# A change to a kernel

A Trainium2 kernel in Tile for eight cores. Each change is traced through the code before it is run; then its result is given, and at the end why.

## The inputs

From the reference program:

~~~python
kernel_name = 'mk_adaln_d1_jaxref_r8_2fb08e'
~~~

The reference program's inputs, by name, type and shape, before any split over the cores:

~~~text
L0_attn_x: bfloat16 [8, 1024, 128]
L0_attn_enc_q: bfloat16 [8, 128, 16]
L0_attn_enc_v: bfloat16 [8, 128, 16]
L0_attn_metric_w1: bfloat16 [128, 64]
L0_attn_metric_b1: bfloat16 [64]
L0_attn_metric_w2: bfloat16 [64, 128]
L0_attn_metric_b2: bfloat16 [128]
L0_attn_base_metric: bfloat16 [8, 16]
L0_attn_hebb_U: bfloat16 [8, 16, 4]
L0_attn_hebb_V: bfloat16 [8, 4, 16]
L0_attn_decoder: bfloat16 [128, 128]
L0_ffn_Wr: bfloat16 [8, 128]
L0_ffn_A: bfloat16 [8, 64, 128]
L0_ffn_Bw: bfloat16 [8, 128, 64]
L0_c: bfloat16 [8, 128]
L0_wmod: bfloat16 [128, 768]
~~~

## The kernel

This version passes the check below. Parts that the changes do not touch are left out, as marked.

~~~python
from contextlib import ExitStack
import numpy as np
import concourse.bass as bass
from concourse import mybir
D = mybir.dt
A = mybir.AluOpType
F = mybir.ActivationFunctionType
X = mybir.AxisListType.X
NH, HD, T, DM = 8, 16, 1024, 128
BIG = 60000.0
SC = 0.25
CHUNKS = ((0, 1, 2), (3,))
def input_shard_spec():
    s = ("core_a", "core_b", "hbm")
    return {"L0_attn_x": (s, None, None), "L0_c": (s, None)}
def _tables():
    p = np.arange(128)
    cols, parts = {}, []
    off = 0
    def add(name, arr):
        nonlocal off
        arr = np.asarray(arr, dtype=np.float64)
        cols[name] = (off, arr.shape[1])
        parts.append(arr)
        off += arr.shape[1]
# ... lines 26 to 29 left out
    add("mask", np.tile(np.concatenate([prev, np.zeros((128, 32)), cur], 1), (1, 4)))
# ... lines 31 to 56 left out
def _layers():
    for p in (1, 2, 4, 8, 16):
        k = p
        while k >= 1:
            yield p, k
            k //= 2
def kernel(tc, ins, outs):
    nc = tc.nc
    V, S, G, P = nc.vector, nc.scalar, nc.gpsimd, nc.tensor
    f16, f32, bf = D.float16, D.float32, D.bfloat16
    out = outs[0]
    big, cols, sm = _tables()
    NB = big.shape[1]
    big_d = nc.inline_tensor(big)
    id_d = nc.inline_tensor(np.eye(128).astype(np.float16))
    sm_d = nc.inline_tensor(sm)
    x_d, c_d = ins["L0_attn_x"], ins["L0_c"]
    LNEXP = "natural_log_exp_and_others"
    with ExitStack() as es:
        sb = es.enter_context(tc.sbuf_pool(name="sb", bufs=1))
        pp = ExitStack()
        ps = pp.enter_context(tc.tile_pool(name="ps", bufs=8, space=bass.MemoryType.PSUM, reuse_waits="tile"))
        def bank(dt=f32, name="bk"):
            return ps.tile([128, 512 if dt == f32 else 1024], dt, name=name, tag="bk")
        def tl(shape, dt, name, **kw):
            return sb.tile(shape, dt, name=name, **kw)
        x8 = tl([128, 8, 128], bf, "x8")
        xa = x_d[0, :, :].rearrange("(b p) d -> p b d", p=128)
        nc.sync.dma_start(out=x8[:, 0:2, :], in_=xa[:, 0:2])
        ccol = tl([128, 1], bf, "ccol")
        nc.scalar.dma_start(out=ccol[:], in_=c_d[:, :].rearrange("a d -> d a"))
        nc.scalar.dma_start(out=x8[:, 2:4, :], in_=xa[:, 2:4])
        S.preload_act_table_set(LNEXP)
        ident_t = tl([128, 128], f16, "ident")
        nc.sync.dma_start(out=ident_t[:], in_=id_d[:, :])
        nc.sync.dma_start(out=x8[:, 4:6, :], in_=xa[:, 4:6])
        nc.sync.dma_start(out=x8[:, 6:8, :], in_=xa[:, 6:8])
        wmod = tl([128, 768], bf, "wmod")
        nc.sync.dma_start(out=wmod[:, 0:256], in_=ins["L0_wmod"][:, 0:256])
        wq = tl([128, NH, HD], bf, "wq")
        nc.sync.dma_start(out=wq[:], in_=ins["L0_attn_enc_q"][:, :, :].rearrange("h d e -> d h e"))
        cs = tl([128, 16], f32, "cs")
        nc.sync.dma_start(out=cs[:], in_=sm_d[:, :])
        nc.sync.dma_start(out=wmod[:, 256:768], in_=ins["L0_wmod"][:, 256:768])
        w1 = tl([128, 64], bf, "w1")
        nc.sync.dma_start(out=w1[:], in_=ins["L0_attn_metric_w1"][:, :])
        b1 = tl([64, 1], bf, "b1")
        nc.sync.dma_start(out=b1[:], in_=ins["L0_attn_metric_b1"][:].rearrange("(p o) -> p o", o=1))
        w2 = tl([64, 128], bf, "w2")
        nc.sync.dma_start(out=w2[:], in_=ins["L0_attn_metric_w2"][:, :])
        b2r = tl([1, 128], bf, "b2r")
        nc.sync.dma_start(out=b2r[:], in_=ins["L0_attn_metric_b2"][:].rearrange("(o n) -> o n", o=1))
        bmr = tl([1, NH, HD], bf, "bmr")
        nc.sync.dma_start(out=bmr[:], in_=ins["L0_attn_base_metric"][:, :].rearrange("(o h) e -> o h e", o=1))
        cb = tl([128, NB], f16, "cb")
        nc.sync.dma_start(out=cb[:], in_=big_d[:, :])
        wv = tl([128, NH, HD], bf, "wv")
        nc.sync.dma_start(out=wv[:], in_=ins["L0_attn_enc_v"][:, :, :].rearrange("h d e -> d h e"))
        dec = tl([128, 128], bf, "dec")
        nc.sync.dma_start(out=dec[:], in_=ins["L0_attn_decoder"][:, :])
        xb = tl([128, 8, 128], bf, "xb")
        nc.sync.dma_start(out=xb[:].rearrange("p (u k) d -> p u (k d)", k=2), in_=x_d[0, :, :].rearrange("(u p k) d -> p u (k d)", p=128, k=2))
        hu = tl([128, 4], bf, "hu")
        nc.sync.dma_start(out=hu[:], in_=ins["L0_attn_hebb_U"][:, :, :].rearrange("h d k -> (h d) k"))
        hv = tl([32, 16], bf, "hv")
        nc.sync.dma_start(out=hv[:], in_=ins["L0_attn_hebb_V"][:, :, :].rearrange("h k e -> (h k) e"))
        wr = tl([8, 128], bf, "wr")
        nc.sync.dma_start(out=wr[:], in_=ins["L0_ffn_Wr"][:, :])
        fa = tl([128, 4, 128], bf, "fa")
        nc.sync.dma_start(out=fa[:], in_=ins["L0_ffn_A"][:, :, :].rearrange("(j e) r h -> (e r) j h", j=4))
        fb = tl([128, 8, 64], bf, "fb")
        nc.sync.dma_start(out=fb[:], in_=ins["L0_ffn_Bw"][:, :, :].rearrange("e h r -> h e r"))
        def cst(name):
            o, n = cols[name]
            return cb[:, o:o + n]
        ident = ident_t[:]
        FT = tl([128, 8, 2, 4, 32], f16, "FT")
        wvec = tl([128, 1], f16, "wvec")
# ... lines 135 to 145 left out
        vp = tl([128, 32, NH, 32], f16, "vp")
        ET = mybir.EngineType
        b1f = tl([64, 1], f32, "b1f")
        b2s = tl([1, 128], f32, "b2s")
        bb = tl([1, 2, 128], f16, "bb")
# ... lines 151 to 162 left out
        st = tl([128, 8, 6], f32, "st")
        mv = tl([128, 8, 2], f32, "mv")
        lv = tl([128, 8], f32, "lv")
        rstd = tl([128, 8], f32, "rstd")
        xT = tl([128, 8, 128], bf, "xT")
        xn = tl([128, 8, 128], f16, "xn")
        hT = tl([128, 64 + T], f16, "hT")
        qt = tl([128, 8, 128], f16, "qt")
        qtm = tl([128, 4, 128], f16, "qtm")
        xc = tl([128, 8, 128], f16, "xc")
        modp = bank(name="modp")
        def bs(k):
            V.bn_stats(st[:, k, :], x8[:, k, :])
        def ba(k):
            V.bn_aggr(mv[:, k, :], st[:, k, :])
        def mkxn(E_, k):
            E_.tensor_scalar(xn[:, k, :], x8[:, k, :], mv[:, k, 0:1], rstd[:, k:k + 1], A.subtract, A.mult)
        G.tensor_copy(wvec[:, 0:1], cs[:, 3:4])
        G.tensor_copy(b1f[:], b1[:])
        G.tensor_scalar(b2s[:], bmr[:].rearrange("o h e -> o (h e)"), 10.0, None, A.mult)
        G.tensor_tensor(b2s[:], b2s[:], b2r[:], A.add)
        G.tensor_copy(bb[:, 0, :], b2s[:])
        bbi = G.tensor_tensor(bb[:, 1, :], b2s[:], bb[:, 0, :], A.subtract)
        warm = bank(name="warm")
        sbk = {}
        with tc.manual_schedule(engines={ET.DVE, ET.PE, ET.Activation, ET.Pool}):
            S.activation(ec[:], ccol[:], F.Exp, scale=-1.0)
            bs(0)
            bs(1)
            ba(0)
            V.tensor_scalar(ec[:], ec[:], 1.0, None, A.add)
            ba(1)
            V.reciprocal(ec[:], ec[:])
            V.tensor_scalar(cen[:], ident, -1.0 / 128, None, A.add)
            xps = []
            for hf in range(2):
                xp_ = bank(name="xp_")
                xps.append(xp_)
                for k in range(4 * hf, 4 * hf + 4):
                    P.matmul(xp_[:, 128 * (k % 4):128 * (k % 4) + 128], lhsT=x8[:, k, :], rhs=ident, start=True, stop=True)
                S.activation(xT[:, 4 * hf:4 * hf + 4, :], xp_[:].rearrange("p (k n) -> p k n", k=4), F.Copy)
                if hf == 0:
                    V.tensor_tensor(scol[:], ec[:], ccol[:], A.mult)
                    bs(2)
                    bs(3)
                    ba(2)
                    ba(3)
            for j in range(2):
                P.matmul(modp[:, j:j + 1], lhsT=wmod[:, 128 * j:128 * j + 128], rhs=scol[:], start=True, stop=True)
            bs(4)
            bs(5)
            V.tensor_scalar(m1[:, 0:1], modp[:, 1:2], 1.0, None, A.add)
            V.tensor_copy(mcol[:, 0:2], modp[:, 0:2])
            V.tensor_copy(sa16[:], modp[:, 0:1])
            V.tensor_scalar(wq1[:], wqf, ca1, None, A.mult)
            ba(4)
            ba(5)
            bs(6)
            wqp = bank(name="wqp")
            P.matmul(wqp[:, 0:128], lhsT=cen[:], rhs=wq1[:], start=True, stop=True)
            P.matmul(wqp[:, 128:256], lhsT=sa16[:].to_broadcast([128, 128]), rhs=wqf, start=True, stop=True)
            S.activation(wqc[:], wqp[:, 0:128], F.Copy)
            S.activation(qrow[:], wqp[:, 128:256], F.Copy)
            bs(7)
            ba(6)
            ba(7)
            S.activation(lv[:], mv[:, :, 1], F.Ln, bias=cs[:, 1:2])
            S.activation(rstd[:], lv[:], F.Exp, scale=-0.5)
            pts = []
            for j in range(2):
                pts.append(bank(name="pt"))
                for k in range(4):
                    P.matmul(pts[j][:, 128 * k:128 * k + 128], lhsT=xT[:, 4 * j + k, :], rhs=wqc[:], start=True, stop=True)
            for k in range(4):
                V.scalar_tensor_tensor(qt[:, k, :], pts[0][:, 128 * k:128 * k + 128], rstd[:, k:k + 1], qrow[:], A.mult, A.add)
                S.activation(qtm[:, k, :], pts[1][:, 128 * k:128 * k + 128], F.Copy, scale=rstd[:, 4 + k:5 + k])
            S.preload_act_table_set("gelu_and_others")
            V.tensor_scalar(qt[:, 0:4, :], qt[:, 0:4, :], 0.0, None, A.max)
            V.tensor_tensor(qt[:, 4:8, :], qtm[:], qrow[:].unsqueeze(1).to_broadcast([128, 4, 128]), A.add)
            V.tensor_scalar(qt[:, 4:8, :], qt[:, 4:8, :], 0.0, None, A.max)
            zp = bank(name="zp")
            for k in range(8):
                P.matmul(zp[:, 0:1], lhsT=qt[:, k, :], rhs=wvec[:], start=(k == 0), stop=(k == 7))
# ... lines 246 to 248 left out
            gel = tl([64, 1], f16, "gel")
            S.activation(gel[:], zp[0:64, 1:2], F.Gelu, bias=b1f[:])
            S.preload_act_table_set(LNEXP)
            mp = bank(name="mp")
            for j in range(2):
                P.matmul(mp[:, 0:128], lhsT=ones1[:], rhs=bb[:, j, :], start=(j == 0), stop=False)
            P.matmul(mp[:, 0:128], lhsT=gel[:].to_broadcast([64, 128]), rhs=w2[:], start=False, stop=True)
            for j in range(2, 6):
                P.matmul(modp[:, j:j + 1], lhsT=wmod[:, 128 * j:128 * j + 128], rhs=scol[:], start=True, stop=True)
            for k in range(3):
                mkxn(V, k)
            V.tensor_copy(mcol[:, 2:6], modp[:, 2:6])
            V.tensor_scalar(m1[:, 1:2], mcol[:, 4:5], 1.0, None, A.add)
            ua = tl([128, 128], f32, "ua")
            mps = tl([128, 128], f32, "mps")
            u0 = tl([128, 128], f32, "u0")
            V.tensor_copy(mps[:], mp[:, 0:128])
            V.scalar_tensor_tensor(ua[:], mps[:], -1.0, mps[:], A.mult, A.min)
            V.tensor_scalar(u0[:], mps[:], 0.1, 0.0, A.mult, A.max)
            S.activation(ua[:], ua[:], F.Exp, scale=0.1)
            S.activation(ua[:], ua[:], F.Ln, bias=1.0)
            V.tensor_tensor(ua[:], ua[:], u0[:], A.add)
            S.activation(ua[:], ua[:], F.Ln, scale=SC * SC)
            srow = tl([128, 128], f16, "srow")
            srow_ins = S.activation(srow[:], ua[:], F.Exp, scale=0.5)
            def vpz(g):
                G.memset(vp[:, g:g + 8].rearrange("p b h e -> p (b h e)").bitcast(f32), 0.0)
            vpz(0)
            for k in range(3, 8):
                mkxn(G, k)
            ub = tl([128, 8, 4], f16, "ub")
            G.tensor_tensor(ub[:], hu[:].unsqueeze(1).to_broadcast([128, 8, 4]), cst("m32").rearrange("p (h k) -> p h k", h=8), A.mult)
            g2 = mcol[:, 2:6:3]
            gsg = tl([128, 2], f32, "gsg")
            gab = tl([128, 2], f32, "gab")
# ... lines 284 to 290 left out
            G.tensor_tensor(gcol[:], gsg[:], gab[:], A.mult)
            cps = tl([128, 130], f16, "cps")
            G.tensor_scalar(cps[:, 0:128], cst("cent"), cb1, None, A.mult)
            G.tensor_copy(cps[:, 128:129], mcol[:, 3:4])
            for g in range(8, 32, 8):
                vpz(g)
            for k in range(8):
                G.tensor_scalar(xc[:, k, :], x8[:, k, :], mv[:, k, 0:1], None, A.subtract)
            for hq in range(4):
                sbk[0, hq] = bank(name="sp_")
                P.matmul(sbk[0, hq][:, 0:384], lhsT=ident, rhs=cst("mask"), start=True, stop=False, skip_group_check=True)
            for _ in range(8):
                P.matmul(warm[:], lhsT=ident, rhs=qt[:, 0:4, :].rearrange("p k n -> p (k n)"), start=True, stop=True)
# ... lines 304 to 310 left out
        def fmul(a, n):
            bs = slice(a, a + n)
            fq = FT[:, bs].rearrange("p b t q e -> p b (t q) e")
            V.tensor_tensor(fq[:, :, :, 0:16], qt[:, bs, :].rearrange("p b (h e) -> p b h e", e=16), srow[:].rearrange("p (h e) -> p h e", e=16).unsqueeze(1).to_broadcast([128, n, 8, 16]), A.mult)
            S.activation(sq[:, bs], fq[:, :, :, 0:16], F.Square)
        def fred(a, n):
            bs = slice(a, a + n)
            V.tensor_reduce(nn[:, bs], sq[:, bs], X, A.add)
        def fhl(j):
            js = slice(4 * j, 4 * j + 4)
            fq = FT[:, js].rearrange("p b t q e -> p b (t q) e")
            nb_ = nn[:, js].unsqueeze(3).to_broadcast([128, 4, 8, 2])
            V.tensor_copy(fq[:, :, :, 16:20:2], nb_)
            V.tensor_tensor(fq[:, :, :, 17:20:2], nb_, fq[:, :, :, 16:20:2], A.subtract)
        def ftr(u):
            fps[u] = [bank(f16, name="fp") for _ in range(2 if u == 0 else 1)]
            for f_ in fps[u]:
                for b in range(2):
                    for t in range(2):
                        P.transpose(f_[:, 256 * t + 128 * b:256 * t + 128 * b + 128], FT[:, 2 * u + b, t].rearrange("p q e -> p (q e)"), ident)
        def fev(u, kind):
            fv = fps[u][-1 if kind else 0][:, 0:512].rearrange("p (t n) -> p t n", t=2)
            o = 256 * u
            dst = lt[:, :, o:o + 256] if kind else ft[:, :, 64 + o:320 + o]
            sc_, bi_ = cs[:, 4 + 2 * kind:5 + 2 * kind], cs[:, 5 + 2 * kind:6 + 2 * kind]
            if u == 3 or (u == 0 and kind):
                S.activation(dst, fv, F.Identity, bias=bi_, scale=sc_)
            else:
                V.tensor_scalar(dst, fv, sc_, bi_, A.mult, A.add)
        R = [16 * len(c) for c in CHUNKS]
        K = [tl([128, 96, R[c]], f16, f"K{c}") for c in range(2)]
        EE = [tl([128, 96, R[c]], f16, f"EE{c}") for c in range(2)]
        nbuf = [[tl([128, 64, R[c]], f16, f"n{c}{i}") for i in range(2)] for c in range(2)]
        def layer(c, li, rs, src, dst, defer=False):
            ops = []
            def tt(o, a, b, op):
                ops.append(lambda: V.tensor_tensor(o, a, b, op))
            def cp(o, a):
                ops.append(lambda: V.tensor_copy(o, a))
            emit_layer(c, li, rs, src, dst, tt, cp)
            if not defer:
                for f in ops:
                    f()
            return ops
        def emit_layer(c, li, rs, src, dst, tt, cp):
            p, k = LAY[li]
            s_, d_ = src[:, 0:64, rs], dst[:, 0:64, rs]
            if k == p:
# ... lines 359 to 367 left out
            def fl(ap):
                if len(ap.shape) == 5:
                    return ap.rearrange("p b m k r -> p b m (k r)") if rs == slice(0, R[c]) else ap
                return ap.rearrange("p b k r -> p b (k r)") if rs == slice(0, R[c]) else ap
            for a_, b_, x_, y_ in prs:
                tt(fl(x_), fl(a_), fl(b_), A.min)
                tt(fl(y_), fl(a_), fl(b_), A.max)
            if k != p:
                n = 2 * p // k
                se = src[:, 0:64, :].rearrange("p (b n k) r -> p b n (k r)", n=n, k=k)
                de = dst[:, 0:64, :].rearrange("p (b n k) r -> p b n (k r)", n=n, k=k)
                cp(de[:, :, 0::n - 1], se[:, :, 0::n - 1])
        LAY = list(_layers())
        def kmin(c, rs):
            V.tensor_tensor(K[c][:, 0:32, rs], K[c][:, 0:32, rs], K[c][:, 64:96, rs], A.min)
        def scores(c, ul):
            u = CHUNKS[c][ul]
            bks = [sbk[u, hq] if (u, hq) in sbk else bank(name="sp_") for hq in range(4)]
            for hq in range(4):
                if (u, hq) in sbk:
                    continue
                P.matmul(bks[hq][:, 0:384], lhsT=ident, rhs=cst("mask"), start=True, stop=False, skip_group_check=True)
            for t in range(2):
                for bpl in range(2):
                    for s in range(4):
                        for hq in range(4):
                            pr = slice(32 * hq, 32 * hq + 32)
                            g = 8 * u + 4 * bpl + s
                            o = 96 * (2 * t + bpl)
                            P.matmul(bks[hq][32 * s:32 * s + 32, o:o + 96], lhsT=lt[pr, t, 32 * g:32 * g + 32], rhs=ft[pr, t, 32 * g:32 * g + 96], start=False, stop=True, skip_group_check=True)
            return bks
        def sevac(c, ul, bks, hqs, E_):
            rs = slice(16 * ul, 16 * ul + 16)
            kv = K[c][:, :, rs].rearrange("p c (b t q) -> p q t b c", t=2, q=4)
            for hq in hqs:
                src = bks[hq][:, 0:384].rearrange("p (t b c) -> p t b c", t=2, b=2)
                if E_ is S:
                    last = S.activation(kv[:, hq], src, F.Relu)
                else:
                    last = V.tensor_scalar(kv[:, hq], src, 0.0, None, A.max)
            return last
        def first(ul):
            rs = slice(16 * ul, 16 * ul + 16)
            kmin(0, rs)
            layer(0, 0, rs, K[0], nbuf[0][0])
        with tc.issue_after(srow_ins.ins), tc.manual_schedule(engines={ET.DVE, ET.PE, ET.Activation}):
# ... lines 414 to 424 left out
            fhl(1)
            V.tensor_copy(ft[:, :, 0:64], ft[:, :, 64:65].to_broadcast([128, 2, 64]))
            b0 = scores(0, 0)
            fev(1, 0)
# ... lines 429 to 436 left out
            first(0)
            b2_ = scores(0, 2)
            sevac(0, 2, b2_, range(4), S)
            first(1)
            fev(3, 0)
            fev(3, 1)
            first(2)
            b3_ = scores(1, 0)
            last = sevac(1, 0, b3_, range(4), S)
        def expop(c, ul):
            rs = slice(16 * ul, 16 * ul + 16)
            d = tl([128, 64, 16], f32, "dd", tag="dd", bufs=2)
            yield S.activation(d[:], K[c][:, 0:64, rs], F.Ln, bias=cs[:, 0:1], scale=1.0 / (SC * SC))
            yield S.activation(d[:], d[:], F.Exp, scale=0.5)
            S.activation(EE[c][:, 0:64, rs], d[:], F.Exp, scale=-1.0)
            G.tensor_tensor(EE[c][:, 64:96, rs], EE[c][:, 0:32, rs], cst("mc").unsqueeze(2).to_broadcast([128, 32, 16]), A.mult)
            yield G.tensor_tensor(EE[c][:, 0:32, rs], EE[c][:, 0:32, rs], EE[c][:, 64:96, rs], A.subtract)
        hb_ = {}
        def pieces1():
            for hf in range(2):
                tp = bank(f16, name="tp")
                for k in range(4):
                    P.transpose(tp[:, 128 * k:128 * k + 128], xn[:, 4 * hf + k, :], ident)
                S.activation(hT[:, 64 + 512 * hf:64 + 512 * hf + 512], tp[:, 0:512], F.Identity, bias=mcol[:, 0:1], scale=ca1)
                if hf == 0:
                    G.tensor_copy(hT[:, 0:64], hT[:, 64:65].to_broadcast([128, 64]))
                yield
            for hf in range(2):
                tp = bank(f16, name="tp")
                for k in range(4):
                    P.transpose(tp[:, 128 * k:128 * k + 128], qt[:, 4 * hf + k, :], ident)
                S.activation(qc[:, 512 * hf:512 * hf + 512], tp[:, 0:512], F.Copy)
                yield
            for gq in range(8):
                pv = bank(name="pv")
                for b in range(4):
                    g = 4 * gq + b
                    P.matmul(pv[0:96, 128 * b:128 * b + 128], lhsT=hT[:, 32 * g:32 * g + 96], rhs=wvf, start=True, stop=True)
                vv = vp[0:96, 4 * gq:4 * gq + 4].rearrange("p b (a two) (x e) -> p (b a) (two x) e", two=2, x=2)[:, :, 0:4:3, :]
                S.activation(vv, pv[0:96, :].rearrange("p (ba two e) -> p ba two e", two=2, e=16), F.Relu)
                yield
            qs = tl([128, T], f16, "qs")
            nqt = bank(name="nqt")
            for j in range(2):
                S.activation(qs[:, 512 * j:512 * j + 512], qc[:, 512 * j:512 * j + 512], F.Square, scale=1.0 / 16)
                for b in range(4 * j, 4 * j + 4):
                    P.matmul(nqt[:, 8 * b:8 * b + 8], lhsT=qs[:, 128 * b:128 * b + 128], rhs=cst("h8"), start=True, stop=True)
                yield
            nqs = tl([128, 64], f32, "nqs")
            S.activation(nqs[:], nqt[:, 0:64], F.Copy)
            rqe = tl([128, 64], f32, "rqe")
            S.activation(rqe[:], nqt[:, 0:64], F.Ln, bias=cs[:, 2:3], scale=256.0)
            S.activation(rqe[:], rqe[:], F.Exp, scale=-0.5)
            G.tensor_scalar(nqs[:], nqs[:], 0.04 / 256, 0.1, A.is_gt, A.mult)
            rqt = tl([128, 8, 8], f16, "rqt")
            G.tensor_tensor(rqt[:].rearrange("p b h -> p (b h)"), rqe[:], nqs[:], A.mult)
            qsc = tl([128, 8, 8, 16], f16, "qsc")
            for j in range(2):
                js = slice(4 * j, 4 * j + 4)
                G.tensor_tensor(qsc[:, js], qt[:, js, :].rearrange("p b (h e) -> p b h e", e=16), rqt[:, js].unsqueeze(3).to_broadcast([128, 4, 8, 16]), A.mult)
            yield
            pb = bank(name="pb")
            fbv = fb[:].rearrange("h (j e) r -> h j (e r)", j=4)
            for j in range(4):
                P.matmul(pb[:, 128 * j:128 * j + 128], lhsT=fbv[:, j, :], rhs=ident, start=True, stop=True)
            S.activation(bt[:], pb[:].rearrange("p (j d) -> p j d", j=4), F.Copy)
            yield
            pa = bank(name="pa")
            for j in range(4):
                P.matmul(pa[:, 128 * j:128 * j + 128], lhsT=fa[:, j, :], rhs=ident, start=True, stop=True)
            S.activation(at[:], pa[:].rearrange("p (j d) -> p j d", j=4), F.Copy)
            yield
            for j in range(4):
                pj = bank(name="pj")
                P.matmul(pj[:, 0:129], lhsT=at[:, j, :], rhs=cps[:, 0:129], start=True, stop=True)
                S.activation(ap_[:, j, 0:129], pj[:, 0:129], F.Copy)
            yield
            qsT = tl([128, T], f16, "qsT")
            for hf in range(2):
                tp = bank(f16, name="tp")
                for k in range(4):
                    P.transpose(tp[:, 128 * k:128 * k + 128], qsc[:, 4 * hf + k].rearrange("p h e -> p (h e)"), ident)
                S.activation(qsT[:, 512 * hf:512 * hf + 512], tp[:, 0:512], F.Copy)
            for j in range(2):
                sl = slice(512 * j, 512 * j + 512)
                hh = bank(name="hh")
                P.matmul(hh[:], lhsT=hm[:].rearrange("p h e -> p (h e)"), rhs=qsT[:, sl], start=True, stop=True)
                S.activation(gt[:, sl], hh[:], F.Copy)
            yield
            for ul in (1, 2, 0):
                yield from expop(0, ul)
        def pieces2():
            yield from expop(1, 0)
        at = tl([128, 4, 128], f16, "at")
        bt = tl([128, 4, 128], f16, "bt")
        ap_ = tl([128, 4, 130], f16, "ap_")
        ut = tl([32, 128], f16, "ut")
        hm0 = tl([128, 16], f32, "hm0")
# ... lines 535 to 547 left out
        x0 = tl([128, 1], f16, "x0")
        x0s = tl([128, 1], bf, "x0s")
        rs0 = tl([1, 1], f32, "rs0")
        l1 = tl([1, 8], f32, "l1")
        pq1 = pieces1()
        def fill(n=1, it=None):
            for _ in range(n):
                next(it or pq1, None)
        def gates1():
# ... lines 557 to 586 left out
            P.matmul(v0p[:, 3:4], lhsT=hm[:].rearrange("p h e -> p (h e)"), rhs=q0[:, 1:2], start=True, stop=True)
            S.activation(n0[:, 2:3], v0p[:, 2:3], F.Ln, bias=cs[:, 2:3], scale=256.0)
            S.activation(n0[:, 0:2], v0p[:, 2:4], F.Copy)
            S.activation(n0[:, 2:3], n0[:, 2:3], F.Exp, scale=-0.5)
            G.tensor_scalar(n0[:, 0:1], n0[:, 0:1], 0.04 / 256, 0.1, A.is_gt, A.mult)
            G.tensor_tensor(n0[:, 0:1], n0[:, 0:1], n0[:, 1:2], A.mult)
            G.tensor_tensor(n0[:, 0:1], n0[:, 0:1], n0[:, 2:3], A.mult)
            G.tensor_tensor(n0[:, 0:1], n0[:, 0:1], q0[:, 0:1], A.add)
            G.tensor_tensor(o0[:], n0[:, 0:1], q0[:, 1:2], A.mult)
            fill(3)
            P.matmul(v0p[:, 4:5], lhsT=decp[:], rhs=o0[:], start=True, stop=False)
            P.matmul(v0p[:, 4:5], lhsT=xc[:, 0, :], rhs=ident[:, 0:1], start=False, stop=True)
            S.activation(x0s[:], v0p[:, 4:5], F.Square)
            S.activation(x0[:], v0p[:, 4:5], F.Copy)
            fill(1)
            lg = bank(name="lg")
            P.matmul(lg[0:1, 8:9], lhsT=x0s[:], rhs=onesb[:], start=True, stop=True)
            P.matmul(lg[0:1, 0:8], lhsT=x0[:], rhs=wrp[:], start=True, stop=True)
            S.activation(rs0[:], lg[0:1, 8:9], F.Ln, bias=cs[0:1, 1:2], scale=1.0 / 128)
            fill(1)
            S.activation(rs0[:], rs0[:], F.Exp, scale=-0.5)
            S.activation(l1[:], lg[0:1, 0:8], F.Copy, scale=rs0[:])
            G.tensor_tensor(l1[:], l1[:], sbwr[:], A.add)
            fill(8)
        def gates():
            m8 = tl([1, 8], f32, "m8")
            V.max(m8[:], l1[:])
            msk = tl([1, 8], f32, "msk")
            G.tensor_scalar(msk[:], l1[:], m8[:, 1:2], None, A.is_ge)
            ls = tl([1, 8], f32, "ls")
            G.tensor_scalar(ls[:], l1[:], m8[:, 0:1], None, A.subtract)
            S.activation(ls[:], ls[:], F.Exp)
            fill(1)
            ex = tl([1, 8], f32, "ex")
            G.tensor_tensor(ex[:], ls[:], msk[:], A.mult)
            sm1 = tl([1, 1], f32, "sm1")
            ej = tl([1, 8], f32, "ej")
            S.activation(ej[:], ex[:], F.Copy, accum_out=sm1[:])
            fill(1)
            S.activation(sm1[:], sm1[:], F.Ln)
            S.activation(sm1[:], sm1[:], F.Exp, scale=-1.0)
            gv = tl([1, 8], f16, "gv")
            S.activation(gv[:], ex[:], F.Copy, scale=sm1[:])
            fill(1)
            gp = bank(name="gp")
            for j in range(2):
                P.matmul(gp[:, 0:4], lhsT=hsel[:, j, :], rhs=gv[:, j:8:2], start=(j == 0), stop=(j == 1))
            gc = tl([128, 4], f32, "gc")
            S.activation(gc[:], gp[:, 0:4], F.Copy)
            btg = tl([128, 4, 128], f16, "btg")
            for j in range(4):
                S.activation(btg[:, j, :], bt[:, j, :], F.Copy, scale=gc[:, j:j + 1])
            fill(1)
            m2p = bank(name="m2p")
            for j in range(4):
                P.matmul(m2p[:, 0:128], lhsT=ap_[:, j, 0:128], rhs=btg[:, j, :], start=(j == 0), stop=False)
            P.matmul(m2p[:, 0:128], lhsT=cps[:, 0:128], rhs=ident, start=False, stop=True)
            k2p = bank(name="k2p")
            for j in range(4):
                P.matmul(k2p[0:1, 0:128], lhsT=ap_[:, j, 128:129], rhs=btg[:, j, :], start=(j == 0), stop=False)
            P.matmul(k2p[0:1, 0:128], lhsT=cps[:, 128:129], rhs=ident, start=False, stop=True)
            k2 = tl([1, 128], f16, "k2")
            m2f = tl([128, 128], f32, "m2f")
            S.activation(m2f[:], m2p[:, 0:128], F.Copy)
            G.tensor_tensor(m2c[:], m2f[:], gb_r, A.mult)
            S.activation(k2[:], k2p[0:1, 0:128], F.Copy)
            P.matmul(k2p[:, 128:256], lhsT=ones1[:], rhs=k2[:], start=True, stop=True)
            k2b = tl([128, 128], f32, "k2b")
            fill(1)
            S.activation(k2b[:], k2p[:, 128:256], F.Copy)
            G.tensor_tensor(k2b[:], k2b[:], gb_r, A.mult)
            for j in range(2):
                G.tensor_tensor(xk[:, 4 * j:4 * j + 4, :], xb[:, 4 * j:4 * j + 4, :], k2b[:].unsqueeze(1).to_broadcast([128, 4, 128]), A.add)
        m2c = tl([128, 128], f16, "m2c")
        xk = tl([128, 8, 128], f16, "xk")
        oT = tl([128, T], f16, "oT")
        ob = tl([128, 4, 2, 128], bf, "ob")
        W = [tl([128, R[c] // 4, 96, 4], f16, f"W{c}") for c in range(2)]
        thr = [tl([128, R[c]], f16, f"thr{c}") for c in range(2)]
        def net(c):
            Rr = R[c]
            ops = []
            cur, bi = K[c], 0
            for li, (p, k) in enumerate(LAY):
                dst = nbuf[c][bi]
                bi ^= 1
                if not (li == 0 and c == 0):
                    ops += layer(c, li, slice(0, Rr), cur, dst, True)
                cur = dst
            f0 = nbuf[c][bi]
            ops.append(lambda: V.tensor_tensor(f0[:, 0:32, :], cur[:, 0:32, :], cur[:, 32:64, :][:, ::-1, :], A.min))
            ops.append(lambda: V.tensor_tensor(f0[:, 32:48, :], f0[:, 0:16, :], f0[:, 16:32, :], A.max))
            ops.append(lambda: V.tensor_tensor(f0[:, 48:56, :], f0[:, 32:40, :], f0[:, 40:48, :], A.max))
            ops.append(lambda: V.tensor_reduce(thr[c][:], f0[:, 48:56, :].rearrange("p c r -> p r c"), X, A.max))
            ops.append(lambda: V.tensor_tensor(cur[:], K[c][:, 0:64, :], thr[c][:].unsqueeze(1).to_broadcast([128, 64, Rr]), A.is_le))
            return ops, cur
        def wmul(E_, c, M, rs):
            def b4(ap):
                return ap.rearrange("p c (b r) -> p c b r", r=4)
            wv_ = W[c][:, rs.start // 4:rs.stop // 4].rearrange("p b c r -> p c b r")
            E_.tensor_tensor(wv_[:, 0:64], b4(M[:, :, rs]), b4(EE[c][:, 0:64, rs]), A.mult)
            E_.tensor_tensor(wv_[:, 64:96], b4(M[:, 0:32, rs]), b4(EE[c][:, 64:96, rs]), A.mult)
        def ties(M):
            ct = tl([128, 32, 8], f16, "ct")
            mr = M[:, :, 0:8]
            G.tensor_tensor(ct[:], mr[:, 0:32], mr[:, 32:64], A.add)
            n = 16
            while n:
                G.tensor_tensor(ct[:, 0:n], ct[:, 0:n], ct[:, n:2 * n], A.add)
                n //= 2
            eq = tl([128, 8], f16, "eq")
            G.tensor_tensor(eq[:], K[0][:, 32, 0:8], thr[0][:, 0:8], A.subtract)
            G.tensor_scalar(eq[:], eq[:], 0.0, None, A.is_equal)
            G.tensor_scalar(ct[:, 0], ct[:, 0], -32.0, None, A.add)
            G.tensor_tensor(eq[:], eq[:], ct[:, 0], A.mult)
            G.tensor_tensor(eq[:], eq[:], EE[0][:, 32, 0:8], A.mult)
            wt0 = W[0][:, 0:2, 32, :]
            G.tensor_tensor(wt0, wt0, eq[:].rearrange("p (b r) -> p b r", r=4), A.subtract)
        evs = [tl([128, 8, 256], bf, f"ev{u}") for u in range(4)]
        ps2 = None
        def bank2(tag, dt=f32, bufs=2, name=None):
            return ps2.tile([128, 512 if dt == f32 else 1024], dt, name=name or tag, tag=tag, bufs=bufs)
        st_ = {}
        def Tr(u, g):
            c, ul = (0, u) if u < 3 else (1, 0)
            if g == 0:
                st_["wt", u] = tl([96, 16, 128], f16, "wt", bufs=2)
            wt = st_["wt", u]
            tp = bank2("wtp", f16)
            for r in range(8):
                P.transpose(tp[0:96, 128 * r:128 * r + 128], W[c][:, 4 * ul + 2 * g + r // 4, :, r % 4], ident)
            src = tp[0:96, :].rearrange("p (r t) -> p r t", r=8)
            S.activation(wt[:, 8 * g:8 * g + 8, :], src, F.Copy)
        def Dn(u):
            wt = st_["wt", u]
            dc = bank2("dc")
            dn, cx = dc[:, 0:256], dc[:, 256:512]
            for h in range(NH):
                hp, h2 = h // 2, h % 2
                P.matmul(dn[32 * hp:32 * hp + 32, :].rearrange("p (b t) -> p b t", b=2), lhsT=cst("onesd")[0:96, 32 * h2:32 * h2 + 32], rhs=wt[:, h:16:8, :], start=(h2 == 0), stop=(h2 == 1))
            for bpl in range(2):
                for s in range(4):
                    g = 8 * u + 4 * bpl + s
                    o = 128 * bpl + 32 * s
                    for h2 in range(2):
                        for hp in range(4):
                            h = 2 * hp + h2
                            P.matmul(cx[32 * hp:32 * hp + 32, o:o + 32], lhsT=vp[0:96, g, h, :], rhs=wt[:, 8 * bpl + h, 32 * s:32 * s + 32], start=(h2 == 0), stop=(h2 == 1), skip_group_check=True)
            rc = tl([128, 256], f32, "rc", bufs=2)
            S.activation(rc[:], dn, F.Ln, bias=cs[:, 0:1])
            S.activation(rc[:], rc[:], F.Exp, scale=-1.0)
            st_["cx", u], st_["rc", u] = cx, rc
        def Rr_(u):
            tsl = slice(256 * u, 256 * u + 256)
            E_ = V if u == 3 else G
            t1 = tl([128, 256], f16, "t1", bufs=2)
            V.tensor_tensor(t1[:], st_["cx", u], st_["rc", u][:], A.mult)
            E_.tensor_tensor(t1[:], t1[:], gt[:, tsl], A.add)
            E_.tensor_tensor(oT[:, tsl], t1[:], qc[:, tsl], A.mult)
        def Xs(u):
            tsl = slice(256 * u, 256 * u + 256)
            xx = bank2("xx")
            xtp, x1p = xx[:, 0:256], xx[:, 256:512]
            P.matmul(xtp, lhsT=decp[:], rhs=oT[:, tsl], start=True, stop=False, skip_group_check=True)
            for k in range(2):
                P.matmul(xx[:, 128 * k:128 * k + 128], lhsT=xc[:, 2 * u + k, :], rhs=ident, start=False, stop=True, skip_group_check=True)
            for k in range(2):
                o = slice(256 + 128 * k, 256 + 128 * k + 128)
                P.matmul(xx[:, o], lhsT=oT[:, 256 * u + k:256 * u + 256:2], rhs=decg[:], start=True, stop=False, skip_group_check=True)
                P.matmul(xx[:, o], lhsT=ident, rhs=xk[:, 2 * u + k, :], start=False, stop=True, skip_group_check=True)
            x1T = tl([128, 256], f16, "x1T", bufs=2)
            x1s = tl([128, 256], bf, "x1s", bufs=2)
            S.activation(x1s[:], xtp, F.Square)
            if u == 3:
                V.tensor_copy(x1T[:], xtp)
            else:
                S.activation(x1T[:], xtp, F.Copy)
            st_["x", u] = (x1T, x1s, x1p)
        def Vs(u):
            x1T, x1s, x1p = st_["x", u]
            yp = bank2("yp")
            for k in range(2):
                P.matmul(yp[:, 256 + k:257 + k], lhsT=x1s[:, k:256:2], rhs=onesb[:], start=True, stop=True)
            rs = tl([128, 2], f32, "rs", bufs=2)
            for k in range(2):
                P.matmul(yp[:, 128 * k:128 * k + 128], lhsT=x1T[:, k:256:2], rhs=m2c[:], start=True, stop=True)
            S.activation(rs[:], yp[:, 256:258], F.Ln, bias=cs[:, 1:2], scale=1.0 / 128)
            S.activation(rs[:], rs[:], F.Exp, scale=-0.5)
            ys = tl([128, 2, 128], f32, "ys", bufs=2)
            if u == 3:
                S.activation(ys[:], x1p.rearrange("p (k d) -> p k d", k=2), F.Copy)
                for k in range(2):
                    V.scalar_tensor_tensor(ob[:, u, k, :], yp[:, 128 * k:128 * k + 128], rs[:, k:k + 1], ys[:, k, :], A.mult, A.add)
            else:
                for k in range(2):
                    S.activation(ys[:, k, :], yp[:, 128 * k:128 * k + 128], F.Copy, scale=rs[:, k:k + 1])
                st_["y", u] = (ys, x1p)
        def Ob(u):
            ys, x1p = st_["y", u]
            V.tensor_tensor(ob[:, u].rearrange("p k d -> p (k d)"), ys[:].rearrange("p k d -> p (k d)"), x1p, A.add)
        def send(u):
            rs = cc.sems[u]
            cc.remote_dma_broadcast_einops(evs[u][:], ob[:, u].rearrange("p k d -> p (k d)"), remote_sem=rs, repeat="R p f -> S p R f")
            cc.wait_inc(rs, 16, acquire=[evs[u][:]])
            o_ = out[:, 256 * u:256 * u + 256, :].rearrange("r (p k) d -> p r (k d)", k=2)
            nc.sync.dma_start(out=o_[:, 0:4], in_=evs[u][:, 0:4, :])
            nc.sync.dma_start(out=o_[:, 4:8], in_=evs[u][:, 4:8, :])
        def TrB(hb):
            if hb == 0:
                st_["wt", 3] = tl([96, 16, 128], f16, "wt", bufs=2)
            wt = st_["wt", 3]
            tp = bank2("wtp", f16)
            for r in range(8):
                P.transpose(tp[0:96, 128 * r:128 * r + 128], W[1][:, 2 * hb + r // 4, :, r % 4], ident)
            src = tp[0:96, :].rearrange("p (r t) -> p r t", r=8)
            V.tensor_copy(wt[:, 8 * hb:8 * hb + 5, :], src[:, 0:5])
            S.activation(wt[:, 8 * hb + 5:8 * hb + 8, :], src[:, 5:8], F.Copy)
# ... lines 804 to 820 left out
        def RB(hb):
            tsl = slice(768 + 128 * hb, 896 + 128 * hb)
            t1 = tl([128, 128], f16, f"t1B{hb}")
            V.tensor_tensor(t1[:], st_["cx", 3, hb], st_["rc", 3, hb][:], A.mult)
            V.tensor_tensor(t1[:], t1[:], gt[:, tsl], A.add)
            V.tensor_tensor(oT[:, tsl], t1[:], qc[:, tsl], A.mult)
# ... lines 827 to 837 left out
        def VB(hb):
# ... lines 839 to 853 left out
            S.activation(rs[ph, :], yp[ph, 256:258], F.Ln, bias=cs[ph, 1:2], scale=1.0 / 128)
            S.activation(rs[ph, :], rs[ph, :], F.Exp, scale=-0.5)
            S.activation(ys[ph, :], xp[ph, 0:256], F.Copy)
            for k in range(2):
                V.scalar_tensor_tensor(ob[ph, 3, k, :], yp[ph, 128 * k:128 * k + 128], rs[ph, k:k + 1], ys[ph, 128 * k:128 * k + 128], A.mult, A.add)
        def sendB(hb):
            ph = slice(64 * hb, 64 * hb + 64)
            rs = cc.sems[3 + hb]
            cc.remote_dma_broadcast_einops(evs[3][ph], ob[ph, 3].rearrange("p k d -> p (k d)"), remote_sem=rs, repeat="R p f -> S p R f")
            cc.wait_inc(rs, 16, acquire=[evs[3][ph]])
            o_ = out[:, 768:1024, :].rearrange("r (p k) d -> p r (k d)", k=2)
            nc.sync.dma_start(out=o_[ph], in_=evs[3][ph])
        def background():
            with tc.issue_after(l1i.ins):
                for ul in range(3):
                    expo(0, ul)
        opsA, MA = net(0)
        opsB, MB = net(1)
        with tc.manual_schedule(engines={ET.DVE, ET.PE, ET.Activation, ET.Pool}):
            gates1()
            for i, f in enumerate(opsA):
                if i == 14:
                    gates()
                    kmin(1, slice(0, 16))
                    fill(100)
                    fill(100, pieces2())
                f()
        pp.close()
        ps2 = es.enter_context(tc.tile_pool(name="ps2", bufs=1, space=bass.MemoryType.PSUM, reuse_waits="tile"))
        cc = es.enter_context(tc.collective(replica_groups=[list(range(8))], shared_outs=[e_[:] for e_ in evs], sems=5))
        nb = [0]
        def dve(n):
            for f in opsB[nb[0]:nb[0] + n]:
                f()
            nb[0] += n
        with tc.manual_schedule(engines={ET.DVE, ET.PE, ET.Activation, ET.Pool}):
            for ul in (1, 2, 0):
                wmul(V, 0, MA, slice(16 * ul, 16 * ul + 16))
            ties(MA)
            Tr(1, 0)
            Tr(1, 1)
            Tr(2, 0)
            Dn(1)
            Tr(2, 1)
            Tr(0, 0)
            Dn(2)
            Tr(0, 1)
            dve(11)
            Rr_(1)
            Xs(1)
            Dn(0)
            dve(11)
            Rr_(2)
            Vs(1)
            dve(9)
            Rr_(0)
            Ob(1)
            send(1)
            Xs(2)
            Vs(2)
            dve(7)
            Ob(2)
            send(2)
            Xs(0)
            Vs(0)
            dve(8)
            Ob(0)
            send(0)
            dve(100)
            wmul(V, 1, MB, slice(0, 8))
            wmul(V, 1, MB, slice(8, 16))
            TrB(0)
            TrB(1)
# ... lines 927 to 937 left out
~~~

## The check

Each version is built for the chip and then run in the instruction-level simulator with its race detector on. The run must end, and the outputs must be finite and agree with the reference within bounds. A version can fail by a data race, a semaphore race, a deadlock, NaN or inf, wrong values, a read of memory that it has not written, or a refusal by the build. The simulator fills memory that was never written with NaN and refuses most reads of bytes that still belong to an earlier tile. Tile gives a tile its slot at its first write; tiles of one tag take their slots in the order in which the code first writes them, while other ready work may be reordered; a deadlock over slots is found when the kernel is built.

## Change 1, to the kernel above

~~~diff
--- before.py
+++ after.py
@@ -90,24 +90,24 @@
         ident_t = tl([128, 128], f16, "ident")
         nc.sync.dma_start(out=ident_t[:], in_=id_d[:, :])
         nc.sync.dma_start(out=x8[:, 4:6, :], in_=xa[:, 4:6])
-        nc.sync.dma_start(out=x8[:, 6:8, :], in_=xa[:, 6:8])
         wmod = tl([128, 768], bf, "wmod")
         nc.sync.dma_start(out=wmod[:, 0:256], in_=ins["L0_wmod"][:, 0:256])
         wq = tl([128, NH, HD], bf, "wq")
         nc.sync.dma_start(out=wq[:], in_=ins["L0_attn_enc_q"][:, :, :].rearrange("h d e -> d h e"))
+        nc.sync.dma_start(out=x8[:, 6:8, :], in_=xa[:, 6:8])
         cs = tl([128, 16], f32, "cs")
         nc.sync.dma_start(out=cs[:], in_=sm_d[:, :])
-        nc.sync.dma_start(out=wmod[:, 256:768], in_=ins["L0_wmod"][:, 256:768])
         w1 = tl([128, 64], bf, "w1")
         nc.sync.dma_start(out=w1[:], in_=ins["L0_attn_metric_w1"][:, :])
+        b2r = tl([1, 128], bf, "b2r")
+        nc.sync.dma_start(out=b2r[:], in_=ins["L0_attn_metric_b2"][:].rearrange("(o n) -> o n", o=1))
+        bmr = tl([1, NH, HD], bf, "bmr")
+        nc.sync.dma_start(out=bmr[:], in_=ins["L0_attn_base_metric"][:, :].rearrange("(o h) e -> o h e", o=1))
         b1 = tl([64, 1], bf, "b1")
         nc.sync.dma_start(out=b1[:], in_=ins["L0_attn_metric_b1"][:].rearrange("(p o) -> p o", o=1))
         w2 = tl([64, 128], bf, "w2")
         nc.sync.dma_start(out=w2[:], in_=ins["L0_attn_metric_w2"][:, :])
-        b2r = tl([1, 128], bf, "b2r")
-        nc.sync.dma_start(out=b2r[:], in_=ins["L0_attn_metric_b2"][:].rearrange("(o n) -> o n", o=1))
-        bmr = tl([1, NH, HD], bf, "bmr")
-        nc.sync.dma_start(out=bmr[:], in_=ins["L0_attn_base_metric"][:, :].rearrange("(o h) e -> o h e", o=1))
+        nc.sync.dma_start(out=wmod[:, 256:768], in_=ins["L0_wmod"][:, 256:768])
         cb = tl([128, NB], f16, "cb")
         nc.sync.dma_start(out=cb[:], in_=big_d[:, :])
         wv = tl([128, NH, HD], bf, "wv")
@@ -178,11 +178,6 @@
         def mkxn(E_, k):
             E_.tensor_scalar(xn[:, k, :], x8[:, k, :], mv[:, k, 0:1], rstd[:, k:k + 1], A.subtract, A.mult)
         G.tensor_copy(wvec[:, 0:1], cs[:, 3:4])
-        G.tensor_copy(b1f[:], b1[:])
-        G.tensor_scalar(b2s[:], bmr[:].rearrange("o h e -> o (h e)"), 10.0, None, A.mult)
-        G.tensor_tensor(b2s[:], b2s[:], b2r[:], A.add)
-        G.tensor_copy(bb[:, 0, :], b2s[:])
-        bbi = G.tensor_tensor(bb[:, 1, :], b2s[:], bb[:, 0, :], A.subtract)
         warm = bank(name="warm")
         sbk = {}
         with tc.manual_schedule(engines={ET.DVE, ET.PE, ET.Activation, ET.Pool}):
@@ -211,23 +206,25 @@
                 P.matmul(modp[:, j:j + 1], lhsT=wmod[:, 128 * j:128 * j + 128], rhs=scol[:], start=True, stop=True)
             bs(4)
             bs(5)
+            ba(4)
+            ba(5)
             V.tensor_scalar(m1[:, 0:1], modp[:, 1:2], 1.0, None, A.add)
             V.tensor_copy(mcol[:, 0:2], modp[:, 0:2])
             V.tensor_copy(sa16[:], modp[:, 0:1])
             V.tensor_scalar(wq1[:], wqf, ca1, None, A.mult)
-            ba(4)
-            ba(5)
             bs(6)
             wqp = bank(name="wqp")
             P.matmul(wqp[:, 0:128], lhsT=cen[:], rhs=wq1[:], start=True, stop=True)
             P.matmul(wqp[:, 128:256], lhsT=sa16[:].to_broadcast([128, 128]), rhs=wqf, start=True, stop=True)
+            S.activation(lv[:, 0:4], mv[:, 0:4, 1], F.Ln, bias=cs[:, 1:2])
+            S.activation(rstd[:, 0:4], lv[:, 0:4], F.Exp, scale=-0.5)
             S.activation(wqc[:], wqp[:, 0:128], F.Copy)
             S.activation(qrow[:], wqp[:, 128:256], F.Copy)
             bs(7)
             ba(6)
             ba(7)
-            S.activation(lv[:], mv[:, :, 1], F.Ln, bias=cs[:, 1:2])
-            S.activation(rstd[:], lv[:], F.Exp, scale=-0.5)
+            S.activation(lv[:, 4:8], mv[:, 4:8, 1], F.Ln, bias=cs[:, 1:2])
+            S.activation(rstd[:, 4:8], lv[:, 4:8], F.Exp, scale=-0.5)
             pts = []
             for j in range(2):
                 pts.append(bank(name="pt"))
@@ -255,7 +252,7 @@
             P.matmul(mp[:, 0:128], lhsT=gel[:].to_broadcast([64, 128]), rhs=w2[:], start=False, stop=True)
             for j in range(2, 6):
                 P.matmul(modp[:, j:j + 1], lhsT=wmod[:, 128 * j:128 * j + 128], rhs=scol[:], start=True, stop=True)
-            for k in range(3):
+            for k in range(5):
                 mkxn(V, k)
             V.tensor_copy(mcol[:, 2:6], modp[:, 2:6])
             V.tensor_scalar(m1[:, 1:2], mcol[:, 4:5], 1.0, None, A.add)
@@ -274,7 +271,13 @@
             def vpz(g):
                 G.memset(vp[:, g:g + 8].rearrange("p b h e -> p (b h e)").bitcast(f32), 0.0)
             vpz(0)
-            for k in range(3, 8):
+            mkxn(G, 5)
+            G.tensor_copy(b1f[:], b1[:])
+            G.tensor_scalar(b2s[:], bmr[:].rearrange("o h e -> o (h e)"), 10.0, None, A.mult)
+            G.tensor_tensor(b2s[:], b2s[:], b2r[:], A.add)
+            G.tensor_copy(bb[:, 0, :], b2s[:])
+            bbi = G.tensor_tensor(bb[:, 1, :], b2s[:], bb[:, 0, :], A.subtract)
+            for k in (6, 7):
                 mkxn(G, k)
             ub = tl([128, 8, 4], f16, "ub")
             G.tensor_tensor(ub[:], hu[:].unsqueeze(1).to_broadcast([128, 8, 4]), cst("m32").rearrange("p (h k) -> p h k", h=8), A.mult)
@@ -373,6 +376,7 @@
                 tt(fl(x_), fl(a_), fl(b_), A.min)
                 tt(fl(y_), fl(a_), fl(b_), A.max)
             if k != p:
+                assert rs == slice(0, R[c])
                 n = 2 * p // k
                 se = src[:, 0:64, :].rearrange("p (b n k) r -> p b n (k r)", n=n, k=k)
                 de = dst[:, 0:64, :].rearrange("p (b n k) r -> p b n (k r)", n=n, k=k)
@@ -440,7 +444,9 @@
             first(1)
             fev(3, 0)
             fev(3, 1)
+            layer(0, 1, slice(0, 32), nbuf[0][0], nbuf[0][1])
             first(2)
+            layer(0, 1, slice(32, 48), nbuf[0][0], nbuf[0][1])
             b3_ = scores(1, 0)
             last = sevac(1, 0, b3_, range(4), S)
         def expop(c, ul):
@@ -451,7 +457,7 @@
             S.activation(EE[c][:, 0:64, rs], d[:], F.Exp, scale=-1.0)
             G.tensor_tensor(EE[c][:, 64:96, rs], EE[c][:, 0:32, rs], cst("mc").unsqueeze(2).to_broadcast([128, 32, 16]), A.mult)
             yield G.tensor_tensor(EE[c][:, 0:32, rs], EE[c][:, 0:32, rs], EE[c][:, 64:96, rs], A.subtract)
-        hb_ = {}
+        st_ = {}
         def pieces1():
             for hf in range(2):
                 tp = bank(f16, name="tp")
@@ -475,6 +481,24 @@
                 vv = vp[0:96, 4 * gq:4 * gq + 4].rearrange("p b (a two) (x e) -> p (b a) (two x) e", two=2, x=2)[:, :, 0:4:3, :]
                 S.activation(vv, pv[0:96, :].rearrange("p (ba two e) -> p ba two e", two=2, e=16), F.Relu)
                 yield
+            pb = bank(name="pb")
+            fbv = fb[:].rearrange("h (j e) r -> h j (e r)", j=4)
+            for j in range(4):
+                P.matmul(pb[:, 128 * j:128 * j + 128], lhsT=fbv[:, j, :], rhs=ident, start=True, stop=True)
+            S.activation(bt[:], pb[:].rearrange("p (j d) -> p j d", j=4), F.Copy)
+            yield
+            pa = bank(name="pa")
+            for j in range(4):
+                P.matmul(pa[:, 128 * j:128 * j + 128], lhsT=fa[:, j, :], rhs=ident, start=True, stop=True)
+            S.activation(at[:], pa[:].rearrange("p (j d) -> p j d", j=4), F.Copy)
+            yield
+            for j in range(4):
+                pj = bank(name="pj")
+                P.matmul(pj[:, 0:129], lhsT=at[:, j, :], rhs=cps[:, 0:129], start=True, stop=True)
+                S.activation(ap_[:, j, 0:129], pj[:, 0:129], F.Copy)
+            yield
+            for ul in (1, 2, 0):
+                yield from expop(0, ul)
             qs = tl([128, T], f16, "qs")
             nqt = bank(name="nqt")
             for j in range(2):
@@ -495,22 +519,6 @@
                 js = slice(4 * j, 4 * j + 4)
                 G.tensor_tensor(qsc[:, js], qt[:, js, :].rearrange("p b (h e) -> p b h e", e=16), rqt[:, js].unsqueeze(3).to_broadcast([128, 4, 8, 16]), A.mult)
             yield
-            pb = bank(name="pb")
-            fbv = fb[:].rearrange("h (j e) r -> h j (e r)", j=4)
-            for j in range(4):
-                P.matmul(pb[:, 128 * j:128 * j + 128], lhsT=fbv[:, j, :], rhs=ident, start=True, stop=True)
-            S.activation(bt[:], pb[:].rearrange("p (j d) -> p j d", j=4), F.Copy)
-            yield
-            pa = bank(name="pa")
-            for j in range(4):
-                P.matmul(pa[:, 128 * j:128 * j + 128], lhsT=fa[:, j, :], rhs=ident, start=True, stop=True)
-            S.activation(at[:], pa[:].rearrange("p (j d) -> p j d", j=4), F.Copy)
-            yield
-            for j in range(4):
-                pj = bank(name="pj")
-                P.matmul(pj[:, 0:129], lhsT=at[:, j, :], rhs=cps[:, 0:129], start=True, stop=True)
-                S.activation(ap_[:, j, 0:129], pj[:, 0:129], F.Copy)
-            yield
             qsT = tl([128, T], f16, "qsT")
             for hf in range(2):
                 tp = bank(f16, name="tp")
@@ -523,8 +531,6 @@
                 P.matmul(hh[:], lhsT=hm[:].rearrange("p h e -> p (h e)"), rhs=qsT[:, sl], start=True, stop=True)
                 S.activation(gt[:, sl], hh[:], F.Copy)
             yield
-            for ul in (1, 2, 0):
-                yield from expop(0, ul)
         def pieces2():
             yield from expop(1, 0)
         at = tl([128, 4, 128], f16, "at")
@@ -607,7 +613,7 @@
             S.activation(rs0[:], rs0[:], F.Exp, scale=-0.5)
             S.activation(l1[:], lg[0:1, 0:8], F.Copy, scale=rs0[:])
             G.tensor_tensor(l1[:], l1[:], sbwr[:], A.add)
-            fill(8)
+            fill(7)
         def gates():
             m8 = tl([1, 8], f32, "m8")
             V.max(m8[:], l1[:])
@@ -655,8 +661,7 @@
             fill(1)
             S.activation(k2b[:], k2p[:, 128:256], F.Copy)
             G.tensor_tensor(k2b[:], k2b[:], gb_r, A.mult)
-            for j in range(2):
-                G.tensor_tensor(xk[:, 4 * j:4 * j + 4, :], xb[:, 4 * j:4 * j + 4, :], k2b[:].unsqueeze(1).to_broadcast([128, 4, 128]), A.add)
+            st_["k2b"] = k2b
         m2c = tl([128, 128], f16, "m2c")
         xk = tl([128, 8, 128], f16, "xk")
         oT = tl([128, T], f16, "oT")
@@ -670,7 +675,7 @@
             for li, (p, k) in enumerate(LAY):
                 dst = nbuf[c][bi]
                 bi ^= 1
-                if not (li == 0 and c == 0):
+                if not (li < 2 and c == 0):
                     ops += layer(c, li, slice(0, Rr), cur, dst, True)
                 cur = dst
             f0 = nbuf[c][bi]
@@ -706,7 +711,6 @@
         ps2 = None
         def bank2(tag, dt=f32, bufs=2, name=None):
             return ps2.tile([128, 512 if dt == f32 else 1024], dt, name=name or tag, tag=tag, bufs=bufs)
-        st_ = {}
         def Tr(u, g):
             c, ul = (0, u) if u < 3 else (1, 0)
             if g == 0:
@@ -876,7 +880,9 @@
                     gates()
                     kmin(1, slice(0, 16))
                     fill(100)
-                    fill(100, pieces2())
+                    k2b = st_["k2b"]
+                    for j in range(2):
+                        G.tensor_tensor(xk[:, 4 * j:4 * j + 4, :], xb[:, 4 * j:4 * j + 4, :], k2b[:].unsqueeze(1).to_broadcast([128, 4, 128]), A.add)
                 f()
         pp.close()
         ps2 = es.enter_context(tc.tile_pool(name="ps2", bufs=1, space=bass.MemoryType.PSUM, reuse_waits="tile"))
@@ -890,6 +896,7 @@
             for ul in (1, 2, 0):
                 wmul(V, 0, MA, slice(16 * ul, 16 * ul + 16))
             ties(MA)
+            p2 = pieces2()
             Tr(1, 0)
             Tr(1, 1)
             Tr(2, 0)
@@ -900,17 +907,20 @@
             Tr(0, 1)
             dve(11)
             Rr_(1)
+            fill(1, p2)
             Xs(1)
             Dn(0)
             dve(11)
             Rr_(2)
             Vs(1)
+            fill(1, p2)
             dve(9)
             Rr_(0)
             Ob(1)
             send(1)
             Xs(2)
             Vs(2)
+            fill(1, p2)
             dve(7)
             Ob(2)
             send(2)
~~~

### Trace

1. The diff in order.
 - DMA hunk: reorders loads of `x8[:, 6:8]`, `wmod[:, 256:768]`, `b2r`, `bmr`, `b1`, `w2` on the sync queue.
 - -178: removes five GpSimd instructions that write `b1f`, `b2s` and `bb`.
 - -211: moves `ba(4)`, `ba(5)` up; splits `lv` and `rstd` into columns 0:4 and 4:8.
 - -255: `mkxn(V, k)` now runs for k = 0..4.
 - -274: after `vpz(0)`, GpSimd runs `mkxn(G, 5)`, the five removed instructions, then `mkxn` for 6 and 7.
 - -373: an assert in the `k != p` branch.
 - -440: layer 1 of chunk 0 in two row slices, `nbuf[0][0]` to `nbuf[0][1]`.
 - -451 and -706: `st_` replaces `hb_` earlier, and its later creation goes.
 - -475 to -523: `pb`, `pa`, `pj` and `expop(0, ul)` move forward in `pieces1`.
 - -607: `fill(8)` becomes `fill(7)`.
 - -655 and -876: the `xk` writes leave `gates` and go after `fill(100)`.
 - -670: `net(0)` skips two layers.
 - -876 to -917: `pieces2` moves into the last block as three `fill(1, p2)`.

2. DMA hunk. Every load still comes before its first reader: `x8[:, 6:8]` before `P.matmul(xp_...)` for k = 6, and `wmod[:, 256:768]` before the `range(2, 6)` matmuls. Each destination is its own region of a named tile. Only arrival times move.

3. Statistics. The new `S.activation(lv[:, 0:4], mv[:, 0:4, 1], F.Ln, ...)` reads `mv` rows 0..3. `ba(0)` and `ba(1)` are at the head of the block, and `ba(2)`, `ba(3)` follow `bs(3)` in the `hf == 0` branch; all precede it. The second half follows `ba(7)`. The readers `rstd[:, k:k + 1]` for k = 0..3 and `rstd[:, 4 + k:5 + k]` come after both halves. In order on ScalarE, the first Ln waits on VectorE work that does not need ScalarE's later `wqc`; no cycle. The split covers all eight columns.

4. `mkxn`. VectorE writes `xn` rows 0..4, GpSimd row 5 and then 6, 7. Rows 0..7 are each written once, before `pieces1` transposes them. GpSimd touches SBUF only here. Closed.

5. The five moved instructions: does each reader of `b1f` and `bb` still come after its writer? Readers in this block, in code order:
 - `S.activation(gel[:], zp[0:64, 1:2], F.Gelu, bias=b1f[:])`
 - `P.matmul(mp[:, 0:128], lhsT=ones1[:], rhs=bb[:, j, :], start=(j == 0), stop=False)` for j = 0 and 1.
 
 The moved writers `G.tensor_copy(b1f[:], b1[:])`, `G.tensor_copy(bb[:, 0, :], b2s[:])` and `bbi = G.tensor_tensor(bb[:, 1, :], ...)` stand after `vpz(0)`. Between them in the code lie the `modp` matmuls for j = 2..5, `mkxn(V, ...)`, `mps`, the `ua` chain and `srow_ins`. So in program order the readers come first.

6. Can a dependency restore the order? Dependencies are derived from the access history as instructions are traced. When `gel` is traced, `b1f` has no write in its history, so no read-after-write edge arises; the later `G.tensor_copy(b1f[:], ...)` is a write after that read and is ordered behind it. The same holds for `bb`: the matmuls for j = 0, 1 are traced with no earlier write, and the two GpSimd writes become writes after reads. `manual_schedule` names ET.DVE, ET.PE, ET.Activation and ET.Pool, and it cannot turn a later write into an earlier producer.

7. Is there another writer of `b1f` or `bb`? Each is created once with `tl` from a `bufs=1` pool, and the only printed writes before were the removed lines. Lines 151 to 162 and 246 to 248 are left out and may not be guessed at; no printed line writes these bytes before the Gelu. Nor can another tile's values legitimately serve: a tile gets its slot at its first write, which now lies after the read. On the printed code, ScalarE's Gelu takes a `[64, 1]` bias of bytes never written, and the PE then takes `bb` likewise. Unwritten memory holds NaN in the simulator. This does not depend on timing, since the later writes are ordered behind the reads; `gel` feeds `mp`, which feeds `mps`, `ua` and `srow`.

8. Sort network. `_layers` yields (1,1), (2,2), (2,1), (4,4)..., so `LAY[1]` has k == p and the assert is not reached by slices 0:32 and 32:48. `first(0)` and `first(1)` write `nbuf[0][0]` rows 0:32 before the first new `layer`, and `first(2)` writes 32:48 before the second. `net(0)` steps through `nbuf[0][0]`, `nbuf[0][1]` for li = 0, 1, and its next source is `nbuf[0][1]`; consistent. Later calls pass `slice(0, Rr)`, with R[0] = 48 and R[1] = 16, satisfying the assert. The bodies in `emit_layer` are partly left out.

9. `pieces1` order. The yields become: 2 + 2 for `hT` and `qc`, 8 for `vp`, then `pb` 13, `pa` 14, `pj` 15, `expop` 16 to 24, then `qs` and the rest. `gates` reads `bt` and `ap_`; these formerly sat at pulls 16 to 18, now at 13 to 15, so one pull fewer in `gates1` still leaves them earlier. `expop(0, ul)` reads `K[0]` rows 0:64, final after the `kmin` calls in `first`. `dd` has two slots, each released by its own last Exp.

10. `xk`. `st_["k2b"] = k2b` is set in `gates()`, and the reader follows at i == 14; the first use of `xk` is in `Xs(1)`. `st_` now exists before both, and removing the second creation keeps the entry. Closed.

11. `pieces2`. `expop(1, 0)` has three yields; three pulls run Ln, Exp, then Exp to `EE[1]` with both GpSimd instructions. All come before `wmul(V, 1, MB, ...)`. `K[1]` had its `kmin` at i == 14, and `opsB` writes `nbuf[1]` and `thr[1]` only. Complete by the reader.

12. Weighing: the hunks in steps 8 to 11 hold on printed lines. The fault is the reads of `b1f` and `bb` ahead of their only printed writers, met first at the Gelu on every schedule. It should surface as a read of unwritten memory, whether reported at build or in simulation; a NaN further on would be its consequence. The forecast is failure by an unwritten read.

Verdict before the run: it reads memory that it has not written, or goes out of bounds (chance of passing: 4 in 100).

### Result

The version read memory that it had not written, or went out of bounds.

~~~text
concourse.bass_interp.WorkerFailure: Worker process crashed during simulation: 1 (exit code 1), 2 (exit code 1), 3 (exit code 1), 4 (exit code 1), 5 (exit code 1), 6 (exit code 1), 7 (exit code 1), 8 (exit code 1)
Worker 1 raised RuntimeError: Attempt to read data for sbuf tensor bb_164 (id: 35) accessed memory that's uninitialized
(The other workers' errors are in this exception's `raised`, and on stderr.)
~~~

## Trying a fix

Steps 5 to 7 found this fault. Worker 1's message names `bb_164`, the `bb` that the `mp` matmuls read before GpSimd writes it; `b1f`, read by the Gelu, has the same slip. The five writers must precede both readers in code order, so they go before `zp`.

~~~diff
--- before.py
+++ after.py
@@ -238,4 +238,9 @@
             V.tensor_tensor(qt[:, 4:8, :], qtm[:], qrow[:].unsqueeze(1).to_broadcast([128, 4, 128]), A.add)
             V.tensor_scalar(qt[:, 4:8, :], qt[:, 4:8, :], 0.0, None, A.max)
+            G.tensor_copy(b1f[:], b1[:])
+            G.tensor_scalar(b2s[:], bmr[:].rearrange("o h e -> o (h e)"), 10.0, None, A.mult)
+            G.tensor_tensor(b2s[:], b2s[:], b2r[:], A.add)
+            G.tensor_copy(bb[:, 0, :], b2s[:])
+            bbi = G.tensor_tensor(bb[:, 1, :], b2s[:], bb[:, 0, :], A.subtract)
             zp = bank(name="zp")
             for k in range(8):
@@ -273,9 +278,4 @@
             vpz(0)
             mkxn(G, 5)
-            G.tensor_copy(b1f[:], b1[:])
-            G.tensor_scalar(b2s[:], bmr[:].rearrange("o h e -> o (h e)"), 10.0, None, A.mult)
-            G.tensor_tensor(b2s[:], b2s[:], b2r[:], A.add)
-            G.tensor_copy(bb[:, 0, :], b2s[:])
-            bbi = G.tensor_tensor(bb[:, 1, :], b2s[:], bb[:, 0, :], A.subtract)
             for k in (6, 7):
                 mkxn(G, k)
~~~

Both `b1f` and `bb` now have their writes traced before the Gelu and the two `mp` matmuls, so each read waits for its writer. The five instructions need only loaded inputs and GpSimd's own results, hence no new cycle and no new space. What remains is a second fault in the reordered `pieces1`, whose bank use meets left-out lines of `gates1`, or in the early layer 1. The printed lines speak for a pass. Chance of passing: 86 in 100.

The patched version passed the check.

The pass confirms that writers placed before their readers close the fault, in the simulator; the patched version was not run on a chip. The patch cures it but gives up the late place behind `vpz(0)` and `mkxn(G, 5)`. The cause's "must precede both readers" is too strong: `b1f` need only precede the Gelu, and the `bb` chain could stand just before the `mp` matmuls. No run tested the other hunks alone.

## Why change 1 failed

Tile draws its edges from the access history in code order: a read traced before any write finds nothing to wait for, and the later writes only become writes after a read. Before the change all five instructions stood ahead of the `manual_schedule` block, so each reader waited for its writer.

A chip would be harmed too: no semaphore puts the read behind the writes, so the matmul could take stale SBUF bytes into the metric (not run).

The trace in hindsight. The forecast was right, and steps 5 to 7 decided it. One claim overreaches. Step 12 says "met first at the Gelu on every schedule", and step 7 has the same order in "the PE then takes `bb` likewise"; the message names `bb`, which PE reads in the `mp` matmuls. In the code those j = 0, 1 matmuls do not depend on `gel`, so PE may reach `bb` before ScalarE reaches `b1f`. Step 12's doubt over build or simulation is settled: it arose in simulation. Step 7 set aside left-out lines, and the message bears out that they had not written all the bytes of `bb` that were read. The patched version keeps the hunks of steps 8 to 11, so its pass covers them together in the simulator; no second fault showed.

To carry over. When a change moves writer instructions later in a Tile kernel, list every reader of each written tile and check that it still stands after the writer in code order, since a read traced before any write gets no wait.
